# Modulated block: sign-weight grouped-query attention, then top-2 mixture of experts

A Trainium2 kernel in raw Bass, and a series of changes to it. Each change is traced through the code, then its result is given.

The kernel normalises and modulates 1024 tokens, projects them with sign weights, runs grouped-query attention over 8 key-value groups, and ends with a shared expert and a top-2 mixture of experts over 31 row tiles. In attention the PE computes one group's scores and value products while it also computes the next group's scores for their maxima. The DVE reduces those maxima and splits the negated maximum into three bf16 rows, which the SP loads beside q so that the score matmul subtracts it before the exponential on the scalar engine. All matmul results lie in the eight banks of `ps`. Counted semaphores order every engine and DMA, and many buffers are rings of two slots.

## The inputs

The reference program's inputs, by name, type and shape:

~~~text
L0_attn_hidden_states: float32 [1, 1024, 512]
L0_attn_q_weight: float32 [512, 512]
L0_attn_q_scale: float32 [512]
L0_attn_k_weight: float32 [128, 512]
L0_attn_k_scale: float32 [128]
L0_attn_v_weight: float32 [128, 512]
L0_attn_v_scale: float32 [128]
L0_attn_o_weight: float32 [512, 512]
L0_attn_o_scale: float32 [512]
L0_ffn_gate_w: float32 [16, 512]
L0_ffn_w_gate_up: float32 [16, 256, 512]
L0_ffn_w_down: float32 [16, 512, 128]
L0_ffn_shared_w_gate_up: float32 [1024, 512]
L0_ffn_shared_w_down: float32 [512, 512]
L0_c: float32 [1, 512]
L0_wmod: float32 [512, 3072]
~~~

## The kernel

This version passes the check below. Parts that the changes do not touch are left out, as marked.

~~~python
import concourse.bass as bass
from concourse import mybir
from contextlib import ExitStack
P = 128
S = 1024
D = 512
KC = D // P
TT = S // P
HALF = 512
NH, NKV, DH = 32, 8, 16
G = NH // NKV
KV = NKV * DH
QK_TILES = (D + KV) // P
PARTS = 3
PAIRS = ((0, 0), (0, 1), (1, 0), (0, 2), (2, 0), (1, 1))
KROWS = len(PAIRS) * DH
AROWS = KROWS + PARTS
E, I, TOPK = 16, 128, 2
SI = 512
TILES = (TOPK * S - E) // P + E
LN_EPS = 1e-5
BIG = 1e6
def build(nc, x, wqkv, wo, qk_scale, v_scale, o_scale, gate, wgu, wd, sgu, sd, c, wmod, out):
    f32, bf16, i32 = mybir.dt.float32, mybir.dt.bfloat16, mybir.dt.int32
    ALU, ACT, AX = mybir.AluOpType, mybir.ActivationFunctionType, mybir.AxisListType.X
    x_t = x.rearrange("(t p) n -> p t n", p=P)
    out_t = out.rearrange("(t p) n -> p t n", p=P)
    wmod_k = wmod.rearrange("(k p) n -> p k n", p=P)
    ctx = ExitStack()
    with ctx:
        def sb(name, shape, dt=f32):
            return ctx.enter_context(nc.sbuf_tensor(name, shape, dt))
        def sem(name):
            return ctx.enter_context(nc.semaphore(name))
        q_parts_d = nc.dram_tensor("q_parts_d", [PARTS, D + KV, S], bf16).ap()
        rows_d = nc.dram_tensor("rows_d", [TILES * P, D], f32).ap()
        moe_d = nc.dram_tensor("moe_d", [TILES * P, D], f32).ap()
# ... lines 38 to 111 left out
        ps = ctx.enter_context(nc.psum_tensor("ps", [P, 8, HALF], f32))
# ... lines 113 to 144 left out
        def parity(g):
            return g % 2
        @block.sync
        def _(sp):
# ... lines 149 to 158 left out
            for j in range(4):
                if j >= 2:
                    sp.wait_ge(mod_mm, j - 1)
                sp.dma_start(wmod_ring[:, j % 2], wmod_k[:, :, j * D:(j + 1) * D]).then_inc(wmod_in[j % 2], 16)
                if j == 1:
# ... lines 164 to 171 left out
            def load_group(g, par):
                for n, (a, b) in enumerate(PAIRS):
                    q = q_parts_d[a, bass.ds(g * (G * DH), G * DH), :].rearrange("(h d) n -> d h n", d=DH)
                    sp.dma_start(q_ring[DH * n:DH * n + DH, par], q).then_inc(qk_in[par], 16)
                    sp.dma_start(k_ring[DH * n:DH * n + DH, par], q_parts_d[b, bass.ds(g * DH + D, DH), :])\
                        .then_inc(qk_in[par], 16)
            def load_max(g, par):
                sp.wait_ge(max_parts, g + 1)
                for a in range(PARTS):
                    sp.dma_start(q_ring[KROWS + a:KROWS + a + 1, par], mparts[:, a, :]).then_inc(max_row_in[par], 16)
            def store_o(g, par, half):
                sp.wait_ge(o_read, g * 2 + half + 1)
                m = g // 2 if isinstance(g, int) else (g - par) // 2
                for hd in range(G):
                    row = par * G * DH + hd * DH
                    for src, dst in ((32 * hd, oT), (32 * hd + DH, den)):
                        sp.dma_start(dst[row:row + DH, bass.ds(m, 1), half * HALF:(half + 1) * HALF]
                                     .rearrange("p a n -> p (a n)"),
                                     ov[src:src + DH, half, :]).then_inc(o_out[half], 16)
            sp.wait_ge(mod_mm, 6)
            load_group(0, 0)
            load_group(1, 1)
            load_max(0, 0)
            def group(g, par, first=False, last=False, loads=True):
                if not first:
                    store_o(g - 1, 1 - par, 1)
                store_o(g, par, 0)
                if not last:
                    load_max(g + 1, 1 - par)
                if loads:
                    sp.wait_ge(scores, g * 32 + 32)
                    load_group(g + 2, par)
            group(0, 0, first=True)
            with sp.Fori(0, 2) as i:
                group(i * 2 + 1, 1)
                group(i * 2 + 2, 0)
            group(5, 1)
            group(6, 0, loads=False)
            group(7, 1, last=True, loads=False)
            store_o(7, 1, 1)
            sp.wait_ge(pv_done, NKV * 16)
            for h in range(2):
                sp.dma_start(x_sb[:, 4 * h:4 * h + 4, :], x_t[:, 4 * h:4 * h + 4, :]).then_inc(x2_in, 16)
            for half in range(2):
                sp.wait_ge(o_out[half], NKV * 2 * G * 16)
            sp.dma_start(wd_sb, wd).then_inc(wd_in, 16)
            sp.wait_ge(o_mm, TT)
            sp.dma_start(sd_sb, sd).then_inc(sd_in, 16)
            sp.wait_ge(rows_out, 16 * TOPK * TT)
            def load_rows(j, b):
                sp.dma_start(xs[:, b, :], rows_d[bass.ds(j * P, P), :]).then_inc(xs_in[b], 16)
            def store_y(j, b):
                sp.wait_ge(y_ready, j + 1)
                sp.dma_start(moe_d[bass.ds(j * P, P), :], y_sb[:, b, :]).then_inc(y_out[b], 16)
            load_rows(0, 0)
            load_rows(1, 1)
            with sp.Fori(0, (TILES - 3) // 2) as i:
                for b in range(2):
                    sp.wait_ge(x_tr, i * 2 + b + 1)
                    load_rows(i * 2 + b + 2, b)
                    store_y(i * 2 + b, b)
            j = TILES - 3
            sp.wait_ge(x_tr, j + 1)
            load_rows(j + 2, 0)
            for b, jj in ((0, j), (1, j + 1), (0, j + 2)):
                store_y(jj, b)
            for t in range(TT):
                sp.wait_ge(out_ready, t + 1)
                sp.dma_start(out_t[:, t, :], x_sb[:, t, :]).then_inc(out_done, 16)
            sp.wait_ge(out_done, 16 * TT)
        @block.gpsimd
        def _(pool):
            nc.gpsimd.memset(ident[:], 0.0).then_inc(consts, 1)
            nc.gpsimd.memset(before[:], 1.0).then_inc(consts, 1)
            nc.gpsimd.memset(ones[:], 1.0).then_inc(consts, 1)
            nc.gpsimd.memset(wgu_sb[:, 0, 0:D], 0.0).then_inc(zero_ready, 1)
            pool.wait_ge(consts, 3)
            nc.gpsimd.affine_select(out=ident[:], in_=ident[:], compare_op=ALU.not_equal, fill=1.0, base=0,
                                    pattern=[[-1, P]], channel_multiplier=1).then_inc(consts, 1)
            nc.gpsimd.affine_select(out=before[:], in_=before[:], compare_op=ALU.is_gt, fill=0.0, base=0,
# ... lines 252 to 264 left out
            pool.wait_ge(v_ones, 1)
            nc.gpsimd.memset(k_ring[KROWS:AROWS, :, :], 1.0).then_inc(k_ones, 1)
            pool.wait_ge(v_ready, 2)
            pool.wait_ge(k_ones, 1)
            pool.wait_ge(zero_out, 16)
            def group_v(g, par):
                nc.gpsimd.tensor_copy(vg[:, par],
                                      v_sb[:, :, bass.ds(g, 1), :].rearrange("p t a n -> p t (a n)"))\
                    .then_inc(vg_ready, 1)
                pool.dma_start(wgu_sb[:, bass.ds(g * 2, 2), :], wgu[:, bass.ds(g * 2, 2), :]).then_inc(wgu_in, 16)
            group_v(0, 0)
            group_v(1, 1)
# ... lines 277 to 282 left out
            for t in range(TT):
                for k in range(TOPK):
                    nc.gpsimd.indirect_dma_start(
                        out=rows_d, out_offset=bass.IndirectOffsetOnAxis(ap=pos[:, k, t:t + 1], axis=0),
                        in_=h2[:, t, :], in_offset=None).then_inc(rows_out, 16)
            pool.wait_ge(y_out[0], 16 * ((TILES + 1) // 2))
            pool.wait_ge(y_out[1], 16 * (TILES // 2))
            pool.wait_ge(s_down, TT)
            for t in range(TT):
# ... lines 292 to 299 left out
        def _(act):
            act.wait_ge(c_in, 16)
            nc.scalar.activation(c_si[:], c_sb[:], ACT.Silu).then_inc(c_ready, 1)
            act.wait_ge(c_ready, 1)
            nc.scalar.activation(c_bc[:], c_si[:].unsqueeze(2).to_broadcast([P, KC, P]), ACT.Copy)\
                .then_inc(c_ready, 1)
            for h in range(2):
                act.wait_ge(var_ready, h + 1)
                nc.scalar.activation(rstd[:, 4 * h:4 * h + 4], rstd[:, 4 * h:4 * h + 4], ACT.Sqrt)\
                    .then_inc(std_ready, 1)
                if h == 0:
                    act.wait_ge(w_in, 16)
                    nc.scalar.activation(absw, signw, ACT.Abs).then_inc(abs_ready, 1)
                    act.wait_ge(abs_ready, 1)
                    nc.scalar.activation(signw, signw, ACT.Sign).then_inc(sign_ready, 1)
            act.wait_ge(wo_in, 16)
            nc.scalar.activation(absw_o, signw_o, ACT.Abs).then_inc(abs_ready, 1)
            act.wait_ge(abs_ready, 2)
            nc.scalar.activation(signw_o, signw_o, ACT.Sign).then_inc(sign_ready, 1)
            for j in range(4, 6):
                act.wait_ge(mod_mm, j - 1)
                act.dma_start(wmod_ring[:, j % 2], wmod_k[:, :, j * D:(j + 1) * D]).then_inc(wmod_in[j % 2], 16)
            def read_o(g, half):
                act.wait_ge(pv_done, g * 16 + 8 * half + 8)
                if not (isinstance(g, int) and g == 0):
                    act.wait_ge(o_out[half], g * (2 * G * 16))
                nc.scalar.activation(ov[:, half, :], ps[:, 4, :], ACT.Copy).then_inc(o_read, 1)
            def group(g, first=False):
                for s in range(16):
                    for i in range(2):
                        act.wait_ge(scores, g * 32 + (2 * s + i + 1))
                        if i == 0 and not (first and s < 2):
                            act.wait_ge(pv_done, g * 16 + (s - 1))
                        nc.scalar.activation(probs[:, (2 * s + i) % 4, :],
                                             ps[:, 2 * i:2 * i + 2, :].rearrange("p b n -> p (b n)"),
                                             ACT.Exp, scale=DH ** -0.5).then_inc(probs_ready, 1)
                    if s == 0 and not first:
                        read_o(g - 1, 1)
                    if s == 8:
                        read_o(g, 0)
# ... lines 340 to 343 left out
            for t in range(TT):
                act.wait_ge(var_ready, 3 + t)
                nc.scalar.activation(rstd[:, t:t + 1], rstd[:, t:t + 1], ACT.Sqrt).then_inc(std_ready, 1)
            for n in range(2 * KC):
                half, k = divmod(n, KC)
                act.wait_ge(h2_t, n + 1)
                nc.scalar.activation(h2T[:, k, half * HALF:(half + 1) * HALF], ps[:, 2 + n % 2, :], ACT.Copy)\
                    .then_inc(h2T_ready, 1)
            act.wait_ge(shift_ready, 1)
            nc.scalar.activation(pr, lg, ACT.Exp).then_inc(exp_ready, 1)
            for n in range(2 * KC):
                act.wait_ge(s_gu, n + 1)
                if n >= 2:
                    act.wait_ge(s_act, n - 1)
                nc.scalar.activation(tmp[:, n % 2, :], ps[:, 4 * (n % 2) + 2, :], ACT.Silu).then_inc(s_silu, 1)
            def silu(j, b, first=False):
                act.wait_ge(gu_mm, j + 1)
                if not first:
                    act.wait_ge(act_ready, j - 1)
                nc.scalar.activation(sg[:, b, :], ps[:, 2 + b, 0:I], ACT.Silu).then_inc(sg_ready, 1)
            def copy_act(j, b, first=False):
                act.wait_ge(act_tr, j + 1)
                if not first:
                    act.wait_ge(dn_mm, j - 1)
                nc.scalar.activation(actT[:, b, :], ps[:, 4 + b, 0:P], ACT.Copy).then_inc(actT_ready, 1)
            def copy_y(j, b, first=False):
                act.wait_ge(dn_mm, j + 1)
                if not first:
                    act.wait_ge(y_out[b], (j - b) * 8)
                nc.scalar.activation(y_sb[:, b, :], ps[:, 6 + b, :], ACT.Copy).then_inc(y_ready, 1)
            silu(0, 0, first=True)
            copy_act(0, 0, first=True)
            silu(1, 1, first=True)
            copy_y(0, 0, first=True)
            copy_act(1, 1, first=True)
            silu(2, 0)
            copy_y(1, 1, first=True)
            with act.Fori(0, (TILES - 3) // 2) as i:
                for b in range(2):
                    j = i * 2 + (b + 2)
                    copy_act(j, b)
                    silu(j + 1, 1 - b)
                    copy_y(j, b)
# ... lines 387 to 390 left out
        def _(dve):
            linked = [0]
            def link(ins):
                linked[0] += 1
                ins.then_inc(dve_chain, 1)
                dve.wait_ge(dve_chain, linked[0])
            V = nc.vector
            def nan_to_num(v, a, mask):
                link(V.tensor_scalar(mask, v, 0.0, 0.0, ALU.mult, ALU.not_equal))
                link(V.tensor_scalar(a, v, 0.0, BIG, ALU.max, ALU.min))
                link(V.scalar_tensor_tensor(out=a, in0=v, scalar=0.0, in1=a, op0=ALU.min, op1=ALU.add))
                link(V.tensor_scalar(a, a, -BIG, None, ALU.max))
                link(V.copy_predicated(v, mask, a))
            z, za, zm = tmp[:, 0, :], tmp[:, 1, :], tmp[:, 2, :].bitcast(i32)
            def norm_stats(t):
                link(V.bn_stats(stats[:, t, :], x_sb[:, t, :]))
                link(V.bn_aggr(mv[:, t, :], stats[:, t, :]))
            for h in range(2):
                dve.wait_ge(x_in, 16 * (h + 1))
                for t in range(4 * h, 4 * h + 4):
                    norm_stats(t)
                V.tensor_scalar(rstd[:, 4 * h:4 * h + 4], mv[:, 4 * h:4 * h + 4, 1], LN_EPS, None, ALU.add)\
                    .then_inc(var_ready, 1)
                dve.wait_ge(std_ready, h + 1)
                link(V.reciprocal(rstd[:, 4 * h:4 * h + 4], rstd[:, 4 * h:4 * h + 4]))
                for t in range(4 * h, 4 * h + 4):
                    V.tensor_scalar(xn[:, t, :], x_sb[:, t, :], mv[:, t, 0:1], rstd[:, t:t + 1],
                                    ALU.subtract, ALU.mult).then_inc(xn_ready, 1)
            dve.wait_ge(w_sums, 1)
            dve.wait_ge(small_in, 48)
            link(V.tensor_scalar(scol[:], ps[:, 0, 0:QK_TILES], 1.0 / D, 1e-8, ALU.mult, ALU.max))
            link(V.tensor_tensor(scol[:], scol[:], qk_sc[:], ALU.mult))
            link(V.tensor_scalar(za[:, 0:KV], ps[:, 1, 0:KV], 1.0 / D, 1e-8, ALU.mult, ALU.max))
            link(V.tensor_tensor(v_sc[:], za[:, 0:KV], v_sc[:], ALU.mult))
            dve.wait_ge(mod_mm, 2)
            for j in range(2):
                link(V.tensor_scalar(mcol[:, j, :], ps[:, 3, KC * j:KC * j + KC], float(j), None, ALU.add))
            for n in range(2 * KC):
                half, k = divmod(n, KC)
                dve.wait_ge(h_t, n + 1)
                V.tensor_scalar(hT[:, k, half * HALF:(half + 1) * HALF], ps[:, n % 2, :],
                                mcol[:, 1, k:k + 1], mcol[:, 0, k:k + 1], ALU.mult, ALU.add).then_inc(hT_ready, 1)
            n = 0
            for half in range(2):
                for m in range(QK_TILES):
                    u = half * (QK_TILES + 1) + m
                    dve.wait_ge(qkv_mm, u + 1)
                    link(V.tensor_scalar(z, ps[:, 2 + u % 2, :], scol[:, m:m + 1], None, ALU.mult))
                    V.engine_nop().then_inc(qkv_read, 1)
                    nan_to_num(z, za, zm)
# ... lines 441 to 446 left out
                    ins = V.tensor_tensor(st[:, 2, :], z, st[:, 1, :], ALU.subtract)
                    ins.then_inc(parts_ready, 1)
                    dve.wait_ge(parts_ready, n + 1)
                    n += 1
# ... lines 451 to 457 left out
                V.tensor_copy(v_sb[:, 4 * half:4 * half + 4, :, 0:DH],
                              z.rearrange("p (t h n) -> p t h n", t=4, h=NKV)).then_inc(v_ready, 1)
                dve.wait_ge(v_ready, half + 1)
            dve.wait_ge(w_sums, 2)
            link(V.tensor_scalar(za, ps[:, 4, :], 1.0 / D, 1e-8, ALU.mult, ALU.max))
            link(V.tensor_tensor(rows[:, 4, :], za, rows[:, 4, :], ALU.mult))
            for j in range(4):
                dve.wait_ge(mod_mm, j + 3)
                src = ps[:, 5 + j % 2, :]
                if j in (0, 3):
                    link(V.tensor_scalar(z, src, 0.0, 2.0, ALU.is_ge, ALU.mult))
                    link(V.scalar_tensor_tensor(out=za, in0=z, scalar=1.0, in1=src, op0=ALU.subtract, op1=ALU.mult))
                    link(V.tensor_scalar(za, za, 0.25, None, ALU.max))
                    ins = V.scalar_tensor_tensor(out=rows[:, j, :], in0=z, scalar=1.0, in1=za,
                                                 op0=ALU.subtract, op1=ALU.mult)
                else:
                    ins = V.tensor_scalar(rows[:, j, :], src, 1.0 if j == 2 else 0.0, None, ALU.add)
                ins.then_inc(mod_read, 1)
                dve.wait_ge(mod_read, j + 1)
            def group_max(g, base):
                for n in range(2 * G * TT):
                    dve.wait_ge(max_scores, g * 64 + (n + 1))
                    V.reduce_max(mxh[:, n:n + 1], ps[:, 5 + n % 2, :], AX).then_inc(max_read, 1)
                dve.wait_ge(max_read, g * 64 + 64)
                pairs = mxh[:].rearrange("p (n k) -> p n k", k=2)
                V.tensor_tensor(mxc[:], pairs[:, :, 0], pairs[:, :, 1], ALU.max).then_inc(max_cols, 1)
                dve.wait_ge(max_cols, g + 1)
                dve.wait_ge(max_t, g + 1)
                k = [0]
                def step(ins):
                    k[0] += 1
                    ins.then_inc(dve_chain, 1)
                    dve.wait_ge(dve_chain, g * 4 + (base + k[0]))
                step(V.tensor_scalar(mneg[:, 0, :], ps[0:G * TT, 7, 0:P], -1.0, None, ALU.mult))
                return step
            def split_max(step, g):
                step(V.tensor_copy(mparts[:, 0, :], mneg[:, 0, :]))
                step(V.tensor_tensor(mneg[:, 1, :], mneg[:, 0, :], mparts[:, 0, :], ALU.subtract))
                step(V.tensor_copy(mparts[:, 1, :], mneg[:, 1, :]))
                V.tensor_tensor(mparts[:, 2, :], mneg[:, 1, :], mparts[:, 1, :], ALU.subtract)\
                    .then_inc(max_parts, 1)
                dve.wait_ge(max_parts, g + 1)
            base = linked[0]
            split_max(group_max(0, base), 0)
            with dve.Fori(0, 3) as i:
                for par in range(2):
                    g = i * 2 + (par + 1)
                    step = group_max(g, base)
                    dve.wait_ge(max_row_in[par], i * 48 + 48)
                    split_max(step, g)
            step = group_max(NKV - 1, base)
            dve.wait_ge(max_row_in[0], 4 * 48)
            split_max(step, NKV - 1)
            linked[0] = base + 4 * NKV
            for half in range(2):
                dve.wait_ge(o_out[half], NKV * 2 * G * 16)
            for m in range(KC):
                link(V.reciprocal(den[:, m, :], den[:, m, :]))
                V.tensor_tensor(oT[:, m, :], oT[:, m, :], den[:, m, :], ALU.mult).then_inc(oT_ready, 1)
            dve.wait_ge(oT_ready, KC)
            for t in range(TT):
# ... lines 519 to 526 left out
                norm_stats(t)
                V.tensor_scalar(rstd[:, t:t + 1], mv[:, t, 1:2], LN_EPS, None, ALU.add).then_inc(var_ready, 1)
                dve.wait_ge(std_ready, 3 + t)
                link(V.reciprocal(rstd[:, t:t + 1], rstd[:, t:t + 1]))
                link(V.tensor_scalar(z, x_sb[:, t, :], mv[:, t, 0:1], rstd[:, t:t + 1], ALU.subtract, ALU.mult))
                link(V.tensor_tensor(z, z, rows[:, 2, :], ALU.mult))
                V.tensor_tensor(h2[:, t, :], z, rows[:, 1, :], ALU.add).then_inc(h2_ready, 1)
                dve.wait_ge(h2_ready, t + 1)
            dve.wait_ge(consts, 7)
            def bc(a):
                return a.unsqueeze(2).to_broadcast([P, TT, E])
            dve.wait_ge(logits, TT)
            lps = ps[:, 4, 0:TT * E].rearrange("p (t e) -> p t e", e=E)
            link(V.tensor_reduce(col[:, 0, :], lps, AX, ALU.max))
            V.tensor_tensor(lg, lps, bc(col[:, 0, :]), ALU.subtract).then_inc(shift_ready, 1)
            dve.wait_ge(exp_ready, 1)
            link(V.tensor_reduce(col[:, 1, :], pr, AX, ALU.add))
# ... lines 544 to 546 left out
            for k in range(TOPK):
                link(V.tensor_reduce(col[:, 2 + k, :], pr, AX, ALU.max))
                link(V.tensor_tensor(cand, pr, bc(col[:, 2 + k, :]), ALU.is_equal))
                link(V.tensor_tensor(cand, cand, rev[:].unsqueeze(1).to_broadcast([P, TT, E]), ALU.mult))
                link(V.tensor_reduce(col[:, 4, :], cand, AX, ALU.max))
                link(V.tensor_tensor(hot[:, k, 0:TT, :], cand, bc(col[:, 4, :]), ALU.is_equal))
                if k == 0:
                    link(V.scalar_tensor_tensor(out=pr, in0=hot[:, 0, 0:TT, :], scalar=-2.0, in1=pr,
                                                op0=ALU.mult, op1=ALU.add))
            V.tensor_tensor(both, hot[:, 0], hot[:, 1], ALU.add).then_inc(hot_ready, 1)
            link(V.tensor_tensor(col[:, 4, :], col[:, 2, :], col[:, 3, :], ALU.add))
            link(V.reciprocal(col[:, 4, :], col[:, 4, :]))
            for k in range(TOPK):
                link(V.tensor_tensor(wcol[:, k, :], col[:, 2 + k, :], col[:, 4, :], ALU.mult))
            dve.wait_ge(ranks, 1)
            total = ps[:, 5, TT * E:(TT + 1) * E]
            link(V.memset(cnt[:], 0.0))
            link(V.tensor_scalar(cnt_i[:, 0, :], total, float(P - 1), None, ALU.add))
            link(V.tensor_scalar(cnt_i[:, 1, :], cnt_i[:, 0, :], 7, None, ALU.arith_shift_right))
            link(V.tensor_copy(cnt[:, 0, :], cnt_i[:, 1, :]))
            link(V.tensor_tensor_scan(cnt[:, 1, :], cnt[:, 0, :], cnt[:, 3, :], 0.0, ALU.add, ALU.add))
            link(V.tensor_tensor(cnt[:, 2, :], cnt[:, 1, :], cnt[:, 0, :], ALU.subtract))
            link(V.tensor_scalar(cnt[:, 2, :], cnt[:, 2, :], float(P), None, ALU.mult))
            link(V.tensor_tensor(lg, ps[:, 5, 0:TT * E].rearrange("p (t e) -> p t e", e=E),
                                 cnt[:, 2, :].unsqueeze(1).to_broadcast([P, TT, E]), ALU.add))
            for k in range(TOPK):
                link(V.tensor_tensor(cand, lg, hot[:, k, 0:TT, :], ALU.mult))
                link(V.tensor_reduce(pos_f[:, k, :], cand, AX, ALU.add))
            V.tensor_copy(pos[:], pos_f[:]).then_inc(pos_ready, 1)
            link(V.tensor_tensor(tile_cmp, tile_no[:].unsqueeze(2).to_broadcast([1, TILES, E]), cnt[0:1, 1, :].unsqueeze(1).to_broadcast([1, TILES, E]),
                                 ALU.is_ge))
            link(V.tensor_reduce(tile_e[:, 0, :], tile_cmp, AX, ALU.add))
            link(V.tensor_scalar(tile_e[:, 1, :], tile_e[:, 0, :], float(E - 1), None, ALU.min))
            V.tensor_copy(tile_ei[:], tile_e[:, 1, :]).then_inc(tile_ready, 1)
            for n in range(2 * KC):
                half, i = divmod(n, KC)
                dve.wait_ge(s_silu, n + 1)
                V.tensor_tensor(asT[:, i, half * HALF:(half + 1) * HALF], tmp[:, n % 2, :],
                                ps[:, 4 * (n % 2) + 3, :], ALU.mult).then_inc(s_act, 1)
            dve.wait_ge(s_act, 2 * KC)
            for t in range(TT):
                dve.wait_ge(s_down, t + 1)
                link(V.tensor_tensor(z, ps[:, t % 2, :], rows[:, 3, :], ALU.mult))
                V.tensor_tensor(x_sb[:, t, :], x_sb[:, t, :], z, ALU.add).then_inc(s_added, 1)
                dve.wait_ge(s_added, t + 1)
            def copy_x(j, b, first=False):
                dve.wait_ge(x_tr, j + 1)
                if not first:
                    dve.wait_ge(gu_mm, j - 1)
                V.tensor_copy(xT[:, b, :], ps[:, b, :]).then_inc(xT_ready, 1)
            def multiply(j, b, first=False):
                dve.wait_ge(sg_ready, j + 1)
                if not first:
                    dve.wait_ge(act_tr, j - 1)
                V.tensor_tensor(act_sb[:, b, :], sg[:, b, :], ps[:, 2 + b, I:2 * I], ALU.mult)\
                    .then_inc(act_ready, 1)
# ... lines 603 to 615 left out
            for t in range(TT):
# ... lines 617 to 620 left out
                link(V.tensor_tensor(z, z, rows[:, 3, :], ALU.mult))
                V.tensor_tensor(x_sb[:, t, :], x_sb[:, t, :], z, ALU.add).then_inc(out_ready, 1)
                dve.wait_ge(out_ready, t + 1)
        @block.tensor
        def _(pe):
            T = nc.tensor
            def mm(o, lhsT, rhs, k, n):
                return T.matmul(o, lhsT, rhs, start=(k == 0), stop=(k == n - 1))
# ... lines 629 to 637 left out
            for j in range(2):
                pe.wait_ge(wmod_in[j], 16)
                for n in range(KC):
                    for k in range(KC):
                        last = mm(ps[:, 3, KC * j + n:KC * j + n + 1], wmod_ring[:, j, k, n * P:(n + 1) * P],
                                  c_si[:, k:k + 1], k, KC)
                last.then_inc(mod_mm, 1)
            pe.wait_ge(abs_ready, 2)
            for k in range(KC):
# ... lines 647 to 676 left out
            for j in range(2, 6):
                pe.wait_ge(wmod_in[j % 2], 16 * (j // 2 + 1))
                if j >= 4:
                    pe.wait_ge(mod_read, j - 3)
                for k in range(KC):
                    last = mm(ps[:, 5 + j % 2, :], c_bc[:, k, :], wmod_ring[:, j % 2, k, :], k, KC)
                last.then_inc(mod_mm, 1)
            pe.wait_ge(mod_read, 4)
            def max_scores_of(g, par, n, first=False):
                hd, t, kh = n // (2 * TT), (n // 2) % TT, n % 2
                if n == 0:
                    pe.wait_ge(qk_in[par], 16 * 2 * len(PAIRS) * (g // 2 + 1) if isinstance(g, int)
                               else (g - par) * 96 + 192)
                if not (first and n < 2):
                    pe.wait_ge(max_read, g * 64 + (n - 1))
                T.matmul(ps[:, 5 + n % 2, :], q_ring[0:KROWS, par, hd, t * P:(t + 1) * P],
                         k_ring[0:KROWS, par, kh * HALF:(kh + 1) * HALF], start=True, stop=True)\
                    .then_inc(max_scores, 1)
            def max_transpose(g):
                pe.wait_ge(max_cols, g + 1)
                T.transpose(ps[0:G * TT, 7, 0:P], mxc[:], ident[:]).then_inc(max_t, 1)
            def score(g, par, s, i, first=False):
                half, kt = divmod(s, TT)
                if s == 0 and i == 0:
                    pe.wait_ge(max_row_in[par], 48 * (g // 2 + 1) if isinstance(g, int) else (g - par) * 24 + 48)
                if not (first and s == 0):
                    pe.wait_ge(probs_ready, g * 32 + (2 * s + i - 1))
                for j in range(2):
                    last = T.matmul(ps[:, 2 * i + j, :], k_ring[0:AROWS, par, kt * P:(kt + 1) * P],
                                    q_ring[0:AROWS, par, 2 * i + j, half * HALF:(half + 1) * HALF],
                                    start=True, stop=True)
                last.then_inc(scores, 1)
            def pv(g, par, s, first=False):
                half, kt = divmod(s, TT)
                pe.wait_ge(probs_ready, g * 32 + (2 * s + 2))
                if s == 0:
                    pe.wait_ge(vg_ready, g + 1)
                if kt == 0 and not (first and half == 0):
                    pe.wait_ge(o_read, g * 2 + half)
                for hd in range(G):
                    last = T.matmul(ps[32 * hd:32 * hd + 32, 4, :], vg[:, par, kt, :],
                                    probs[:, (2 * s + hd // 2) % 4, (hd % 2) * HALF:(hd % 2 + 1) * HALF],
                                    start=(kt == 0), stop=(kt == TT - 1))
                last.then_inc(pv_done, 1)
            def group(g, par, first=False, last=False):
                n = 0
                for s in range(16):
                    for i in range(2):
                        score(g, par, s, i, first)
                        for _ in range(3 - i):
                            if not last and n < 2 * G * TT:
                                max_scores_of(g + 1, 1 - par, n)
                                n += 1
                    if s > 0:
                        pv(g, par, s - 1, first)
                    elif not first:
                        pv(g - 1, 1 - par, 15)
                    if s == 13 and not last:
                        max_transpose(g + 1)
            pe.wait_ge(k_ones, 1)
            for n in range(2 * G * TT):
                max_scores_of(0, 0, n, first=True)
            max_transpose(0)
            group(0, 0, first=True)
            with pe.Fori(0, 3) as i:
                group(i * 2 + 1, 1)
                group(i * 2 + 2, 0)
            group(NKV - 1, 1, last=True)
            pv(NKV - 1, 1, 15)
            pe.wait_ge(sign_ready, 2)
            pe.wait_ge(oT_ready, KC)
# ... lines 748 to 770 left out
            def shared_up(n):
                half, i = divmod(n, KC)
                if n >= 2:
                    pe.wait_ge(s_act, n - 1)
                for u in range(2):
                    for k in range(KC):
                        last = mm(ps[:, 4 * (n % 2) + 2 + u, :], sgu_sb[:, k, u * SI + i * P:u * SI + (i + 1) * P],
                                  h2T[:, k, half * HALF:(half + 1) * HALF], k, KC)
                last.then_inc(s_gu, 1)
            shared_up(0)
            shared_up(1)
            pe.wait_ge(hot_ready, 1)
            counts = ps[:, 5, 0:(TT + 1) * E]
            T.matmul(counts, before[:], both.rearrange("p t e -> p (t e)"), start=True, stop=False)
            for t in range(TT):
                n = TT - t
                last = T.matmul(ps[:, 5, (t + 1) * E:(TT + 1) * E], ones[:],
                                both[:, t:t + 1, :].to_broadcast([P, n, E]), start=False, stop=(t == TT - 1))
            last.then_inc(ranks, 1)
            pe.wait_ge(pos_ready, 1)
            for n in range(2, 2 * KC):
                shared_up(n)
            pe.wait_ge(sd_in, 16)
            pe.wait_ge(s_act, 2 * KC)
            for t in range(TT):
                if t >= 2:
                    pe.wait_ge(s_added, t - 1)
                for i in range(KC):
                    last = mm(ps[:, t % 2, :], asT[:, i, t * P:(t + 1) * P], sd_sb[:, i, :], i, KC)
                last.then_inc(s_down, 1)
            pe.wait_ge(s_added, TT)
            def transpose_x(j, b, first=False):
                pe.wait_ge(xs_in[b], (j - b) * 8 + 16)
                if not first:
                    pe.wait_ge(xT_ready, j - 1)
                for k in range(KC):
                    last = T.transpose(ps[:, b, k * P:(k + 1) * P], xs[:, b, k * P:(k + 1) * P], ident[:])
                last.then_inc(x_tr, 1)
            def expert_of(j):
                return pe.value_load(tile_ei[0:1, bass.ds(j, 1)], min_val=0, max_val=E - 1)
            def gate_up(j, b, e, first=False):
                pe.wait_ge(xT_ready, j + 1)
                if not first:
                    pe.wait_ge(act_ready, j - 1)
                w = wgu_sb[:, bass.ds(e, 1), :].rearrange("p a n -> p (a n)")
                for k in range(KC):
                    last = mm(ps[:, 2 + b, 0:2 * I], xT[:, b, k * P:(k + 1) * P], w[:, k * 2 * I:(k + 1) * 2 * I], k, KC)
                last.then_inc(gu_mm, 1)
            def transpose_act(j, b, first=False):
                pe.wait_ge(act_ready, j + 1)
                if not first:
                    pe.wait_ge(actT_ready, j - 1)
                T.transpose(ps[:, 4 + b, 0:P], act_sb[:, b, :], ident[:]).then_inc(act_tr, 1)
            def down(j, b, e, first=False):
                pe.wait_ge(actT_ready, j + 1)
                if not first:
                    pe.wait_ge(y_ready, j - 1)
                T.matmul(ps[:, 6 + b, :], actT[:, b, :], wd_sb[:, bass.ds(e, 1), :].rearrange("p a n -> p (a n)"),
                         start=True, stop=True).then_inc(dn_mm, 1)
# ... lines 830 to 860 left out
def kernel(**inputs):
# ... lines 862 to 865 left out
    def chunks(w_t):
        return w_t.reshape(-1, P, w_t.shape[-1]).transpose(1, 0, 2)
    def columns(v):
        return v.reshape(-1, P).T
# ... lines 870 to 886 left out
    args = [nc.dram_tensor(k, v.shape, mybir.dt.from_np(v.dtype), kind="ExternalInput").ap() for k, v in arrays.items()]
    out = nc.dram_tensor("out", (S, D), mybir.dt.float32, kind="ExternalOutput").ap()
# ... lines 889 to 892 left out
~~~

## The check

Each version is built for the chip and then run in the instruction-level simulator with its race detector on. The run must end, and the outputs must be finite and agree with the reference within bounds. A version can fail by a data race (a PSUM bank conflict among them), a semaphore race, a deadlock, NaN or inf, wrong values, a read of memory that it has not written, or a refusal by the build. The simulator fills memory that was never written with NaN and refuses most reads of bytes that still belong to an earlier tile.

## Change 1, to the kernel above

~~~diff
--- before.py
+++ after.py
@@ -422,9 +422,10 @@
             link(V.tensor_tensor(scol[:], scol[:], qk_sc[:], ALU.mult))
             link(V.tensor_scalar(za[:, 0:KV], ps[:, 1, 0:KV], 1.0 / D, 1e-8, ALU.mult, ALU.max))
             link(V.tensor_tensor(v_sc[:], za[:, 0:KV], v_sc[:], ALU.mult))
-            dve.wait_ge(mod_mm, 2)
             for j in range(2):
-                link(V.tensor_scalar(mcol[:, j, :], ps[:, 3, KC * j:KC * j + KC], float(j), None, ALU.add))
+                dve.wait_ge(mod_mm, j + 1)
+                ins = V.tensor_scalar(mcol[:, j, :], ps[:, 3, KC * j:KC * j + KC], float(j), None, ALU.add)
+                link(ins)
             for n in range(2 * KC):
                 half, k = divmod(n, KC)
                 dve.wait_ge(h_t, n + 1)
~~~

The change replaces the DVE's single wait for mod_mm to reach 2 with a wait for j + 1 inside the loop that fills mcol. Two things are to be checked: whether the PE has no write to bank 3 of ps in flight while the DVE reads the columns for j = 0, and whether both halves of mcol are complete before hT is computed from them.

The PE's turn j writes `ps[:, 3, KC * j + n:KC * j + n + 1]`: columns 0 to 3 for j = 0 and 4 to 7 for j = 1, all in bank 3 on 128 partitions. `last.then_inc(mod_mm, 1)` comes once after the 16 matmuls of each turn, and the second turn opens only with `pe.wait_ge(wmod_in[j], 16)`, which a weight load meets. The DVE's first turn now waits for `mod_mm` to reach 1. At that count the 16 matmuls of j = 1 are free to run, and their turn waits for nothing from the DVE. The read of columns 0 to 3 and the writes of columns 4 to 7 meet unordered in one bank. The Trainium skill's page "PSUM — Partial Sum Buffer" states that two engines on one bank and quadrant collide even at disjoint columns, and that the read returns wrong data.

Both `mcol` instructions pass through `link`, which waits for `dve_chain` after each, and j = 1 waits for `mod_mm` at 2. Both halves are therefore complete before the `hT` loop. The fault is the shared bank alone.

Verdict: it fails with a data race.

Result: the version failed with a data race.

~~~text
PsumBankConflict: PSUM bank conflict (core 0): DVE READ(ps) and the earlier PE WRITE(ps) both use PSUM bank 3, partitions 0-31, and nothing orders them: the earlier instruction is PE instruction #49 and engine DVE is only synchronized with PE instructions through #40. Two engines may not access one 2048-byte PSUM bank within the same 32-partition quadrant at the same time, reads included and whether or not their bytes overlap (here partitions 0-127 on PE and 0-127 on DVE): the bank is one single-ported RAM per partition and the hardware does not arbitrate. On trn2 the NEFF runs to completion and NRT reports TRAINIUM_NC_ERROR_TYPE_PSUM_COLLISION (NRT_EXEC_COMPLETED_WITH_ERR, code 1004), a colliding read can return corrupted data and a colliding Activation or DVE write is mostly dropped; measured for every pairing of a PE write, an Activation read or write and a DVE read or write in one block, clean across quadrants and across banks. Order the two with a semaphore wait, or put them on different banks. (neuron-cc's scheduler fences such pairs, in a pass concourse does not run; Tile serializes the accesses to each PSUM bank.)
[cut]
~~~

## Change 2, to the kernel above

~~~diff
--- before.py
+++ after.py
@@ -19,6 +19,7 @@
 SI = 512
 TILES = (TOPK * S - E) // P + E
 LN_EPS = 1e-5
+MAX_BANKS = 3
 BIG = 1e6
 def build(nc, x, wqkv, wo, qk_scale, v_scale, o_scale, gate, wgu, wd, sgu, sd, c, wmod, out):
     f32, bf16, i32 = mybir.dt.float32, mybir.dt.bfloat16, mybir.dt.int32
@@ -220,21 +221,15 @@
             sp.wait_ge(rows_out, 16 * TOPK * TT)
             def load_rows(j, b):
                 sp.dma_start(xs[:, b, :], rows_d[bass.ds(j * P, P), :]).then_inc(xs_in[b], 16)
-            def store_y(j, b):
-                sp.wait_ge(y_ready, j + 1)
-                sp.dma_start(moe_d[bass.ds(j * P, P), :], y_sb[:, b, :]).then_inc(y_out[b], 16)
             load_rows(0, 0)
             load_rows(1, 1)
             with sp.Fori(0, (TILES - 3) // 2) as i:
                 for b in range(2):
                     sp.wait_ge(x_tr, i * 2 + b + 1)
                     load_rows(i * 2 + b + 2, b)
-                    store_y(i * 2 + b, b)
             j = TILES - 3
             sp.wait_ge(x_tr, j + 1)
             load_rows(j + 2, 0)
-            for b, jj in ((0, j), (1, j + 1), (0, j + 2)):
-                store_y(jj, b)
             for t in range(TT):
                 sp.wait_ge(out_ready, t + 1)
                 sp.dma_start(out_t[:, t, :], x_sb[:, t, :]).then_inc(out_done, 16)
@@ -371,6 +366,8 @@
                 if not first:
                     act.wait_ge(y_out[b], (j - b) * 8)
                 nc.scalar.activation(y_sb[:, b, :], ps[:, 6 + b, :], ACT.Copy).then_inc(y_ready, 1)
+                act.wait_ge(y_ready, j + 1)
+                act.dma_start(moe_d[bass.ds(j * P, P), :], y_sb[:, b, :]).then_inc(y_out[b], 16)
             silu(0, 0, first=True)
             copy_act(0, 0, first=True)
             silu(1, 1, first=True)
@@ -477,7 +474,7 @@
             def group_max(g, base):
                 for n in range(2 * G * TT):
                     dve.wait_ge(max_scores, g * 64 + (n + 1))
-                    V.reduce_max(mxh[:, n:n + 1], ps[:, 5 + n % 2, :], AX).then_inc(max_read, 1)
+                    V.reduce_max(mxh[:, n:n + 1], ps[:, 5 + n % MAX_BANKS, :], AX).then_inc(max_read, 1)
                 dve.wait_ge(max_read, g * 64 + 64)
                 pairs = mxh[:].rearrange("p (n k) -> p n k", k=2)
                 V.tensor_tensor(mxc[:], pairs[:, :, 0], pairs[:, :, 1], ALU.max).then_inc(max_cols, 1)
@@ -488,7 +485,7 @@
                     k[0] += 1
                     ins.then_inc(dve_chain, 1)
                     dve.wait_ge(dve_chain, g * 4 + (base + k[0]))
-                step(V.tensor_scalar(mneg[:, 0, :], ps[0:G * TT, 7, 0:P], -1.0, None, ALU.mult))
+                step(V.tensor_scalar(mneg[:, 0, :], ps[0:G * TT, 5, 0:P], -1.0, None, ALU.mult))
                 return step
             def split_max(step, g):
                 step(V.tensor_copy(mparts[:, 0, :], mneg[:, 0, :]))
@@ -687,14 +684,16 @@
                 if n == 0:
                     pe.wait_ge(qk_in[par], 16 * 2 * len(PAIRS) * (g // 2 + 1) if isinstance(g, int)
                                else (g - par) * 96 + 192)
-                if not (first and n < 2):
-                    pe.wait_ge(max_read, g * 64 + (n - 1))
-                T.matmul(ps[:, 5 + n % 2, :], q_ring[0:KROWS, par, hd, t * P:(t + 1) * P],
+                if n >= MAX_BANKS:
+                    pe.wait_ge(max_read, g * 64 + (n - MAX_BANKS + 1))
+                elif n == 0 and not first:
+                    pe.wait_ge(max_parts, g)
+                T.matmul(ps[:, 5 + n % MAX_BANKS, :], q_ring[0:KROWS, par, hd, t * P:(t + 1) * P],
                          k_ring[0:KROWS, par, kh * HALF:(kh + 1) * HALF], start=True, stop=True)\
                     .then_inc(max_scores, 1)
             def max_transpose(g):
                 pe.wait_ge(max_cols, g + 1)
-                T.transpose(ps[0:G * TT, 7, 0:P], mxc[:], ident[:]).then_inc(max_t, 1)
+                T.transpose(ps[0:G * TT, 5, 0:P], mxc[:], ident[:]).then_inc(max_t, 1)
             def score(g, par, s, i, first=False):
                 half, kt = divmod(s, TT)
                 if s == 0 and i == 0:
~~~

The change rotates the max scores over three banks of ps, moves the max transpose to bank 5, and issues the moe_d stores from copy_y on the scalar queue. Two things are to be checked: whether the max_parts and max_read waits keep each bank from being rewritten before its DVE read, and whether y_ready and y_out order each y_sb slot's copy, store and reuse.

With `5 + n % MAX_BANKS` a group's 64 matmuls rotate over banks 5, 6 and 7. From n = 3 the PE waits for `max_read` at g * 64 + n - 2, which includes read n - 3, the bank's previous one. In group 0, n = 0 to 2 stand behind `pe.wait_ge(mod_read, 4)`. In later groups n = 0 waits for `max_parts` at g, raised after the previous group's 64 reads and its `mneg` step. That count is already there: the PE's first `score` needs rows that `load_max` sends behind it. The transpose waits for `max_cols`, which follows read 63 in bank 5, and `mneg` reads bank 5 after `max_t`. Each bank is read before it is rewritten.

`copy_y` waits for `y_out[b]` at (j - b) * 8, which is 16 for each earlier store of the slot. The Trainium skill's page "DMA: Bandwidth & Descriptors" says the full 16 means that all data landed. The Copy raises `y_ready`, and `act.wait_ge(y_ready, j + 1)` holds the store until the Copy is done. Copy, store and reuse are in order.

Verdict: it passes the check.

Result: the version passed the check.

## Change 3, on top of change 2

~~~diff
--- before.py
+++ after.py
@@ -221,6 +221,9 @@
             sp.wait_ge(rows_out, 16 * TOPK * TT)
             def load_rows(j, b):
                 sp.dma_start(xs[:, b, :], rows_d[bass.ds(j * P, P), :]).then_inc(xs_in[b], 16)
+            def store_y(j, b):
+                sp.wait_ge(y_ready, j + 1)
+                sp.dma_start(moe_d[bass.ds(j * P, P), :], y_sb[:, b, :]).then_inc(y_out[b], 16)
             load_rows(0, 0)
             load_rows(1, 1)
             with sp.Fori(0, (TILES - 3) // 2) as i:
@@ -719,17 +722,22 @@
                 last.then_inc(pv_done, 1)
             def group(g, par, first=False, last=False):
                 n = 0
+                def maxima(count):
+                    nonlocal n
+                    for _ in range(count):
+                        if not last and n < 2 * G * TT:
+                            max_scores_of(g + 1, 1 - par, n)
+                            n += 1
                 for s in range(16):
-                    for i in range(2):
-                        score(g, par, s, i, first)
-                        for _ in range(3 - i):
-                            if not last and n < 2 * G * TT:
-                                max_scores_of(g + 1, 1 - par, n)
-                                n += 1
+                    score(g, par, s, 0, first)
+                    maxima(2)
+                    score(g, par, s, 1, first)
+                    maxima(2)
                     if s > 0:
                         pv(g, par, s - 1, first)
                     elif not first:
                         pv(g - 1, 1 - par, 15)
+                    maxima(1)
                     if s == 13 and not last:
                         max_transpose(g + 1)
             pe.wait_ge(k_ones, 1)
~~~

The change spreads each step's five max-score matmuls as two, two and one around the scores and pv, and defines store_y again on the SP without calling it. Two things are to be checked: whether every PE wait in the new order can be met by work that does not sit behind it, and whether all 64 max_scores_of calls precede max_transpose at s == 13.

Step s now issues `score(g, par, s, 0, first)`, two maxima, `score(g, par, s, 1, first)`, two maxima, the pv of step s - 1, then one. From n = 3, maximum n waits for `max_read` at its group's base plus n - 2, so for reads 0 to n - 3, whose matmuls the PE issued earlier. For n = 0, `max_parts` is already met, since the step's first `score` waited for rows loaded after it. The two scores wait for the exponentials of step s - 1, whose scores were issued one step before. Those exponentials need pv only up to s - 3, issued in step s - 2. `pv(g, par, 8, first)` at s = 9 needs `o_read` at 2g + 1; the scalar engine raises it after pv 0 to 7, the last issued in step 8. No wait depends on later PE work.

Steps 0 to 11 issue 60 maxima, and step 12 issues its four before pv, so n is 64 there and its `maxima(1)` adds nothing. `max_transpose` at s == 13 follows all of them. The new `store_y` is never called, so it issues no DMA.

Verdict: it passes the check.

Result: the version passed the check.
